# A change to a kernel

A Trainium2 kernel in raw Bass. Each change is traced through the code before it is run; then its result is given, and at the end why.

## The inputs

From the reference program:

~~~python
kernel_name = 'mk_xattn_seq_d2_seqx_r8_81db83'
~~~

The reference program's inputs, by name, type and shape:

~~~text
x: float32 [64, 64, 256]
ctx_2048: float32 [64, 64, 256]
mask_1x1xSxS2_fc1: float32 [1, 1, 64, 64]
mask_Bx1xSxS2_ff1: float32 [64, 1, 64, 64]
L0_xattn_ln1_s: float32 [256]
L0_xattn_ln1_b: float32 [256]
L0_xattn_w_qkv: float32 [256, 768]
L0_xattn_b_qkv: float32 [768]
L0_xattn_w_ao: float32 [256, 256]
L0_xattn_b_ao: float32 [256]
L0_xattn_ln2_s: float32 [256]
L0_xattn_ln2_b: float32 [256]
L0_xattn_w_q: float32 [256, 256]
L0_xattn_b_q: float32 [256]
L0_xattn_w_kv: float32 [256, 512]
L0_xattn_b_kv: float32 [512]
L0_xattn_w_co: float32 [256, 256]
L0_xattn_b_co: float32 [256]
L0_xattn_ln3_s: float32 [256]
L0_xattn_ln3_b: float32 [256]
L0_xattn_w1: float32 [256, 1024]
L0_xattn_b1: float32 [1024]
L0_xattn_w2: float32 [1024, 256]
L0_xattn_b2: float32 [256]
L1_xattn_ln1_w: float32 [256]
L1_xattn_ln1_b: float32 [256]
L1_xattn_ln2_w: float32 [256]
L1_xattn_ln2_b: float32 [256]
L1_xattn_maa_x: float32 [256]
L1_xattn_maa_w1: float32 [256, 160]
L1_xattn_maa_w2: float32 [5, 32, 256]
L1_xattn_maa_stack: float32 [1, 5, 256]
L1_xattn_time_decay: float32 [256]
L1_xattn_td_w1: float32 [256, 64]
L1_xattn_td_w2: float32 [64, 256]
L1_xattn_u: float32 [32, 8, 1]
L1_xattn_Wr: float32 [256, 256]
L1_xattn_Wk: float32 [256, 256]
L1_xattn_Wv: float32 [256, 256]
L1_xattn_Wg: float32 [256, 256]
L1_xattn_Wo: float32 [256, 256]
L1_xattn_gn_w: float32 [256]
L1_xattn_gn_b: float32 [256]
L1_xattn_ffn_maa_k: float32 [256]
L1_xattn_ffn_maa_r: float32 [256]
L1_xattn_Wfk: float32 [256, 256]
L1_xattn_Wfr: float32 [256, 256]
L1_xattn_Wfv: float32 [256, 256]
~~~

## The kernel

This version passes the check below. Parts that the changes do not touch are left out, as marked.

~~~python
import concourse.bass as bass
from concourse import mybir
from contextlib import ExitStack
import numpy as np
FP32 = mybir.dt.float32
ALU = mybir.AluOpType
ACT = mybir.ActivationFunctionType
AX = mybir.AxisListType
B, S, C = 64, 64, 256
P = 128
HALVES = C // P
TILES = B * S // P
# ... lines 13 to 18 left out
RH, RS = 32, 8
HPH = RH // HALVES
DM, DD, NMIX = 32, 64, 5
# ... lines 22 to 36 left out
def semaphores(nc, ctx, *names):
    return [ctx.enter_context(nc.semaphore(n)) for n in names]
def col(core, name, i):
    return core.cols[:, COLS[name][0] + i:COLS[name][0] + i + 1]
# ... lines 41 to 45 left out
    core.loads = {
        "tables": [(core.cols[:, :], dram["cols"]), (core.ident[:, :], dram["ident"]),
                   (core.parity[:, :, :], dram["parity"]), (core.self_mask[:, :], dram["self_mask"])],
        "qkv": [whole["w_qkv"]],
        "self": [*bias_rows, whole["w_ao"]],
        "cross": [(core.cross_mask[:, :], dram["cross_mask"]), whole["w_q"], whole["w_kv"], whole["w_co"]],
# ... lines 52 to 59 left out
    core.load_counts = {phase: 16 * len(group) for phase, group in core.loads.items()}
def attention(core, ctx):
    nc = core.nc
    LN_S, LN_B = ("ln1_s", "ln2_s"), ("ln1_b", "ln2_b")
    B_K, B_V = ("b_k_self", "b_k_cross"), ("b_v_self", "b_v_cross")
# ... lines 65 to 76 left out
    def sb(name, shape):
        return ctx.enter_context(nc.sbuf_tensor(f"att_{name}", shape, FP32))
# ... lines 79 to 112 left out
    def there(k, t):
        return not isinstance(t, int) or 0 <= k * TILES + t < ALL
# ... lines 115 to 168 left out
    def gpsimd_part(pool):
        def add_bias(k, t):
# ... lines 171 to 173 left out
            nc.gpsimd.tensor_tensor(xt, xt, core.rows[:, k, :], ALU.add).then_inc(bias_added, 1)
        def add_mask(k, t, u, half):
            bias = core.cross_bias[:, ds(t, S)] if k else core.self_bias[:, :]
# ... lines 177 to 182 left out
            nc.gpsimd.tensor_tensor(zs, zs, bias.unsqueeze(1).to_broadcast([P, PAIRS, S]),
                                    ALU.add).then_inc(biased, 1)
# ... lines 185 to 200 left out
        nc.gpsimd.memset(core.maa_w2b[:, :, :], 0.0).then_inc(zeroed, 1)
        nc.gpsimd.memset(core.td_w2[:, :, :], 0.0).then_inc(zeroed, 1)
# ... lines 203 to 206 left out
    def tensor_part(pe):
        def attend(k, t, u):
# ... lines 209 to 215 left out
            for pair in range(PAIRS):
                for e in range(2):
                    keys = slice(e * S, (e + 1) * S)
                    for b in range(BPT):
                        rows = slice(b * S, (b + 1) * S)
# ... lines 221 to 223 left out
        def transpose_probs(k, t, u):
# ... lines 225 to 229 left out
            for pair in range(PAIRS):
                for b in range(BPT):
                    rows = slice(b * S, (b + 1) * S)
# ... lines 233 to 235 left out
        def score(k, t):
# ... lines 237 to 243 left out
            for half in range(HALVES):
                for g in range(4):
                    rows = slice(32 * g, 32 * (g + 1))
# ... lines 247 to 337 left out
    def scalar_part(act):
        def invert_deviations(i):
# ... lines 340 to 343 left out
            nc.scalar.activation(core.norm_tmp[:, 0, part], core.norm_tmp[:, 2, part], ACT.Ln,
                                 bias=core.eps[:, :]).then_inc(logged, 1)
            act.wait_ge(logged, i + 1)
            nc.scalar.activation(core.rstd[:, part], core.norm_tmp[:, 0, part], ACT.Exp, scale=-0.5).then_inc(rstd_ready, 1)
        def normalise(k, t, u):
# ... lines 349 to 355 left out
            nc.scalar.activation(xn[:, u % 2, :], core.x[:, ds(t, C)], ACT.Identity, scale=core.rstd[:, ds(t, 1)],
                                 bias=core.neg_mean[:, ds(t, 1)]).then_inc(xn_ready, 1)
# ... lines 358 to 385 left out
        def exps(k, t, u):
# ... lines 387 to 389 left out
            for half in range(HALVES):
                act.wait_ge(shifted, HALVES * n + half + 1)
                nc.scalar.activation(probs[:, u % 2, half * 4:(half + 1) * 4, :].rearrange("p r k -> p (r k)"),
                                     z[:, u % 2, half, :], ACT.Exp).then_inc(probs_ready, 1)
# ... lines 394 to 401 left out
        def copy_heads(k, t):
# ... lines 403 to 406 left out
            for half in range(HALVES):
                last = nc.scalar.activation(headsT[:, half, :], hh[:, half * P:(half + 1) * P], ACT.Identity,
                                            bias=col(core, B_V[k], half))
# ... lines 410 to 438 left out
    def vector_part(dve, prepare):
# ... lines 440 to 451 left out
        def spreads(i):
# ... lines 453 to 458 left out
            nc.vector.tensor_tensor(a, m2_even[:, part], m2_odd[:, part], ALU.add)
            nc.vector.tensor_tensor(b, mean_even[:, part], mean_odd[:, part], ALU.subtract)
            nc.vector.tensor_tensor(core.neg_mean[:, part], mean_even[:, part], mean_odd[:, part],
                                    ALU.add).then_inc(norm_step, 1)
        def variances(i):
            part = slice(*LN_PARTS[i])
            a, b, c = (core.norm_tmp[:, j, part] for j in range(3))
            dve.wait_ge(norm_step, 3 * i + 1)
            nc.vector.tensor_tensor(b, b, b, ALU.mult).then_inc(norm_step, 1)
            dve.wait_ge(norm_step, 3 * i + 2)
            nc.vector.tensor_scalar(b, b, 0.25, None, ALU.mult).then_inc(norm_step, 1)
            dve.wait_ge(norm_step, 3 * i + 3)
            nc.vector.scalar_tensor_tensor(out=c, in0=a, scalar=1.0 / C, in1=b, op0=ALU.mult,
                                           op1=ALU.add).then_inc(var_ready, 1)
        def shifts(i):
            part = slice(*LN_PARTS[i])
            dve.wait_ge(rstd_ready, i + 1)
            nc.vector.scalar_tensor_tensor(out=core.neg_mean[:, part], in0=core.neg_mean[:, part], scalar=-0.5,
                                           in1=core.rstd[:, part], op0=ALU.mult, op1=ALU.mult).then_inc(norm_ready, 1)
        def apply_mask(k, t, u):
# ... lines 479 to 483 left out
            for half in range(HALVES):
                nc.vector.tensor_tensor(
                    z[:, u % 2, half, :].rearrange("p (g e k) -> p g e k", g=4, e=2),
                    scores[:, :, half * P:(half + 1) * P].rearrange("p g (e k) -> p g e k", e=2),
                    mask.unsqueeze(1).unsqueeze(1).to_broadcast([P, 4, 2, S]), ALU.mult).then_inc(masked, 1)
# ... lines 489 to 493 left out
        def pad_keys(k, t):
# ... lines 495 to 498 left out
            for half in range(HALVES):
                last = nc.vector.scalar_tensor_tensor(
# ... lines 501 to 503 left out
                    scalar=col(core, B_K[k], half),
                    in1=core.parity[:, :, :].unsqueeze(3).to_broadcast([P, 2, BPT, S]), op0=ALU.add, op1=ALU.mult)
            last.then_inc(k_copied, 1)
        def divide(k, t):
# ... lines 508 to 514 left out
            nc.vector.tensor_tensor(
                heads[:, :].rearrange("p (r e d) -> p e r d", e=2, d=HD), outs[:, :, :, 0:HD],
                recip[:, :].rearrange("p (e r) -> p e r", e=2).unsqueeze(3).to_broadcast([P, 2, PAIRS, HD]),
                ALU.mult).then_inc(heads_ready, 1)
        def add_residual(k, t):
# ... lines 520 to 523 left out
            nc.vector.tensor_tensor(xt, proj[:, 0:C], xt, ALU.add).then_inc(x_ready, 1)
            dve.wait_ge(x_ready, n + 1)
            nc.vector.bn_stats(core.stats[:, ds(t, 6)], xt).then_inc(stats_ready, 1)
        def cross_masks():
            dve.wait_ge(core.loaded["cross"], core.load_counts["cross"])
            nc.vector.tensor_scalar(core.cross_bias[:, :], core.cross_mask[:, :], -1.0, MASKED, ALU.add,
                                    ALU.mult).then_inc(masks_set, 1)
# ... lines 531 to 566 left out
        for k, kind in enumerate(("self", "cross")):
# ... lines 568 to 570 left out
        nc.vector.tensor_scalar(core.self_bias[:, :], core.self_mask[:, :], -1.0, MASKED, ALU.add,
                                ALU.mult).then_inc(masks_set, 1)
# ... lines 573 to 582 left out
MIX = (1, 2, 0, 3, 4)
NW, NV, NK, NR, NG = range(NMIX)
CH = 2
RT = CH * P
RB = RT // S
# ... lines 588 to 601 left out
def late_phase(core, out):
    nc = core.nc
    w = core.w
    with ExitStack() as ctx:
        def sb(name, shape):
            return ctx.enter_context(nc.sbuf_tensor(f"late_{name}", shape, FP32))
# ... lines 608 to 617 left out
        xa = sb("xa", [P, HALVES, RB, S + 1])
        sx = sb("sx", [P, HALVES, RB, S])
        xin = sb("xin", [P, HALVES, RT])
        mixer_a = sb("mixer_a", [P, RT])
        mixer_b = sb("mixer_b", [P, P])
        mixed = sb("mixed", [P, 2, HALVES, RT])
        xm = [*(sb(f"xm{i}", [P, HALVES, RT])[:, :, :] for i in range(2)),
              core.shared[:, 13328:13840].rearrange("p (h t) -> p h t", h=HALVES)]
        decay_in = sb("decay_in", [P, P])
        decay_exp = sb("decay_exp", [P, HALVES * RB, S])
# ... lines 628 to 633 left out
        wT = sb("wT", [P, 2, HALVES, JG, RB, S])
        bonus = core.shared[:, 17936:18448].rearrange("p (a b) -> p a b", b=256)
        u_sum = core.rows[:, 0, :].rearrange("p (h n) -> p h n", h=HALVES)
        bonus_v = core.shared[:, 11792:12816].rearrange("p (a b) -> p a b", b=512)
        st = core.shared[:, 0:4096].rearrange("p (a b c d) -> p a b c d", b=2, c=4, d=64)
        o = core.shared[:, 15376:15888]
        centred = core.shared[:, 13840:14352]
        squares = core.shared[:, 14352:14864]
        mean = sb("mean", [P, CH * RH])
        on = core.shared[:, 12816:13328]
# ... lines 644 to 649 stand in the diff
        ch_relu = core.shared[:, 11280:11792]
        hidden = hT[:, :, :].rearrange("p h t -> p (h t)")
        ch_xk, ch_xr = (hidden[:, i * 2 * HALVES * RT:(i + 1) * 2 * HALVES * RT].rearrange("p (u h t) -> p u h t", u=2, h=HALVES)
                        for i in range(2))
        ch_kk, ch_rr = (core.weights["w1"][:, i * 2 * HALVES * RT:(i + 1) * 2 * HALVES * RT].rearrange("p (u n) -> p u n", u=2)
                        for i in range(2))
# ... lines 656 to 667 left out
        names = ("gxn_ready gxnT_ready gln_ready up_ready gelu_ready down_ready mlp_bias mlp_x run_stats_ready moments_ready "
                 "logged rstd_ready shift_ready "
                 "xn_ready xnT_ready xa_ready u_ready sx_ready xin_ready mixer_ready mixer_tanh mix_ready mixed_ready "
                 "xm_ready decay_ready decay_tanh proj_ready copied gate_ready gate_done decay_expd w_ready "
# ... lines 672 to 675 left out
        (gxn_ready, gxnT_ready, gln_ready, up_ready, gelu_ready, down_ready, mlp_bias, mlp_x, run_stats_ready, moments_ready,
         logged, rstd_ready, shift_ready,
         xn_ready, xnT_ready, xa_ready, u_ready, sx_ready, xin_ready, mixer_ready, mixer_tanh, mix_ready, mixed_ready,
         xm_ready, decay_ready, decay_tanh, proj_ready, copied, gate_ready, gate_done, decay_expd, w_ready,
# ... lines 680 to 682 left out
        ch_names = ("xn_ready xnT_ready xc_ready sx_ready mixed_ready key_ready relu_ready kk_ready recept_ready rr_ready "
# ... lines 684 to 696 left out
        def there(r):
            return not isinstance(r, int) or 0 <= r < RUNS
# ... lines 699 to 749 left out
        def _(pool):
            att.gpsimd(pool)
            def add_mlp_bias(g):
                pool.wait_ge(gxn_ready, g + 1)
                xs = core.x[:, ds(g, CH * C)].rearrange("p (j c) -> p j c", j=CH)
                nc.gpsimd.tensor_tensor(xs, xs, core.rows[:, 2, :].unsqueeze(1).to_broadcast([P, CH, C]),
                                        ALU.add).then_inc(mlp_bias, 1)
            def step_back(r):
                pool.wait_ge(xa_ready, r + 1)
                if later(r):
                    pool.wait_ge(mixed_ready, r * NMIX)
                nc.gpsimd.tensor_tensor(sx[:, :, :, :].rearrange("p h b t -> p (h b) t"),
# ... lines 762 to 764 left out
            def make_bonus(r, u):
# ... lines 766 to 768 left out
                nc.gpsimd.tensor_tensor(bonus[:, :, :], rT[:, u, :, :],
                                        kT[:, u, :, :, :].rearrange("p h b t -> p h (b t)"),
                                        ALU.mult).then_inc(bonus_ready, 1)
            def mix(r, m):
                pool.wait_ge(mixed_ready, r * NMIX + m + 1)
                if m >= XM:
                    pool.wait_ge(proj_ready, r * NMIX + m - XM + 1)
                nc.gpsimd.tensor_tensor(
                    xm[m % XM].rearrange("p h (b t) -> p (h b) t", t=S),
                    mixed[:, m % 2, :, :].rearrange("p h (b t) -> p (h b) t", t=S),
                    xa[:, :, :, 1:S + 1].rearrange("p h b t -> p (h b) t"), ALU.add).then_inc(xm_ready, 1)
            def read(r, u, n):
# ... lines 781 to 783 left out
                nc.gpsimd.tensor_tensor(states, states, rT[:, u, half, :].unsqueeze(1).to_broadcast([P, JG, RT]),
                                        ALU.mult).then_inc(pool_read_ready, 1)
            def scale(r):
# ... lines 787 to 790 left out
                nc.gpsimd.tensor_tensor((on_last if is_last(r) else on)[:, :].rearrange("p (c j h) -> p c j h", c=CH, j=RS),
                                        (centred_last if is_last(r) else centred)[:, :].rearrange("p (c j h) -> p c j h", c=CH, j=RS),
                                        heads.unsqueeze(2).to_broadcast([P, CH, RS, RH]), ALU.mult).then_inc(on_ready, 1)
            def body(s, u):
# ... lines 795 to 798 left out
                for n in range(GROUPS_R):
# ... lines 800 to 805 left out
                    if n >= 3 and there(s + 1):
                        mix(s + 1, n - 3)
# ... lines 808 to 835 left out
        def _(pe):
# ... lines 837 to 846 left out
            def up(g, q):
# ... lines 848 to 854 left out
                bank = (mlp, proj)[q % 2]
                for h in (2 * q, 2 * q + 1):
                    for kb in range(HALVES):
                        last = nc.tensor.matmul(bank[:, (h % 2) * RT:(h % 2 + 1) * RT], w["w1"][:, kb, h * P:(h + 1) * P],
# ... lines 859 to 869 left out
            def transpose(r):
                pe.wait_ge(xn_ready, r + 1)
                if later(r):
                    pe.wait_ge(decay_expd, r)
                for half in range(HALVES):
                    for c in range(CH):
                        a = half * RT + c * P
                        last = nc.tensor.transpose(small[:, a:a + P], xn[:, c, half * P:(half + 1) * P], core.ident[:, :])
                last.then_inc(xnT_ready, 1)
            def mixer(r):
                pe.wait_ge(xin_ready, r + 1)
                for kb in range(HALVES):
                    nc.tensor.matmul(small[:, 0:RT], w["maa_w1"][:, kb, 0:P], xin[:, kb, :],
                                     start=(kb == 0), stop=(kb == HALVES - 1))
                for kb in range(HALVES):
                    for c in range(CH):
                        last = nc.tensor.matmul(small[c * DD:c * DD + DM, RT:RT + P], w["maa_w1"][:, kb, P:P + DM],
                                                xin[:, kb, c * P:(c + 1) * P], start=(kb == 0), stop=(kb == HALVES - 1))
                last.then_inc(mixer_ready, 1)
            def mix_pair(r, m):
# ... lines 890 to 897 left out
                else:
                    pe.wait_ge(mixed_ready, r * NMIX + m)
                for half in range(HALVES):
                    for k, bank in ((m, even), (m + 1, odd)):
                        rows = slice(MIX[k] * DM, (MIX[k] + 1) * DM)
                        last = nc.tensor.matmul(bank[:, half * RT:(half + 1) * RT],
                                                core.maa_w2a[rows, half * P:(half + 1) * P], mixer_a[rows, :],
                                                start=True, stop=True)
# ... lines 906 to 917 stand in the diff
                if m == NW:
                    pe.wait_ge(gelu_ready, runs_by(r + 3) * HIDDEN)
                    for kb in range(HALVES):
                        for c in range(CH):
                            last = nc.tensor.matmul(proj[c * DD:(c + 1) * DD, 0:P], w["td_w1"][:, kb, :],
                                                    xm[m % XM][:, kb, c * P:(c + 1) * P],
# ... lines 924 to 937 left out
                bank = {NV: proj, NK: k_bank, NR: r_bank, NG: proj}[m]
                for half in range(HALVES):
                    for kb in range(HALVES):
                        last = nc.tensor.matmul(bank[:, half * RT:(half + 1) * RT], w[name][:, kb, half * P:(half + 1) * P],
                                                xm[m % XM][:, kb, :], start=(kb == 0), stop=(kb == HALVES - 1))
                last.then_inc(proj_ready, 1)
            def decay(r):
# ... lines 945 to 955 stand in the diff
                pe.wait_ge(u_ready, 1)
                if later(r - 1):
                    pe.wait_ge(y_ready, r - 1)
                else:
                    pe.wait_ge(mixed_ready, (r + 1) * NMIX)
                for half in range(HALVES):
                    last = nc.tensor.matmul(even[:, 0:RT], u_sum[:, half, :], bonus[:, half, :],
                                            start=(half == 0), stop=(half == HALVES - 1))
                last.then_inc(bonus_sum_ready, 1)
            def sum_heads(r, q):
# ... lines 966 to 972 left out
                for jl in range(JQ):
                    rows = slice(jl * RH, (jl + 1) * RH)
                    states = st[:, q * PER_SUM + jl // JG, jl % JG, :, :].rearrange("p b t -> p (b t)")
                    last = nc.tensor.matmul(o_bank[rows, jq * RT:(jq + 1) * RT], core.head_sum[:, half, 0:RH], states,
                                            start=(half == 0), stop=(half == HALVES - 1))
                last.then_inc(summed, 1)
            def transpose_o(r):
# ... lines 980 to 983 left out
                for c in range(CH):
                    for jq in range(HALVES):
                        a = c * C + jq * P
                        last = nc.tensor.transpose(small[:, a:a + P], o[:, jq * RT + c * P:jq * RT + (c + 1) * P],
                                                   core.ident[:, :])
                last.then_inc(oT_ready, 1)
            def transpose_on(r):
                pe.wait_ge(on_ready, r + 1)
                pe.wait_ge(mixed_ready, runs_by(r + 3) * NMIX)
                if is_last(r):
                    pe.wait_ge(y_ready, r)
                for half in range(HALVES):
                    for c in range(CH):
                        a = half * RT + c * P
                        last = nc.tensor.transpose(even[:, a:a + P], (on_last if is_last(r) else on)[:, c * C + half * P:c * C + (half + 1) * P],
                                                   core.ident[:, :])
                last.then_inc(onT_ready, 1)
            def project_out(r):
                pe.wait_ge(y_ready, r + 1)
                for c in range(CH):
                    for kb in range(HALVES):
                        a = kb * RT + c * P
                        last = nc.tensor.matmul(odd[:, c * C:(c + 1) * C], yT[:, a:a + P], w["WoT"][:, kb, :],
                                                start=(kb == 0), stop=(kb == HALVES - 1))
                last.then_inc(out_ready, 1)
            def body(s, u):
                old, now, mixing, norm, mlp_run = there(s - 1), there(s), there(s + 1), there(s + 2), there(s + 3)
                if now:
                    project(s, NR)
                if mlp_run:
                    mlp_transpose(s + 3)
                if there(s - 2):
                    transpose_on(s - 2)
                if early(s - 1):
                    ch_values(early_run(s - 1, 1), 1)
                if now:
# ... lines 1020 to 1030 stand in the diff
                    mixer(s + 1)
                if mlp_run:
                    up(s + 3, 0)
                    up(s + 3, 1)
                if mixing:
                    mix_pair(s + 1, 0)
# ... lines 1037 to 1046 left out
                    mix_pair(s + 1, 2)
                    project(s + 1, NW)
                if now:
                    sum_heads(s, 0)
                    sum_heads(s, 1)
                if early(s):
# ... lines 1053 to 1062 stand in the diff
                if mlp_run:
                    down(s + 3, 1)
                if s_is(s, RUNS - 1):
                    ch_transpose(EARLY, 0)
                if early(s):
                    ch_keys(early_run(s, 1), 1)
                if mlp_run:
# ... lines 1070 to 1197 left out
        def _(act):
            exps, copy_probs, copy_heads, invert_attention = att.scalar(act)
            def mlp_normalise(g):
# ... lines 1201 to 1203 left out
                for c in range(CH):
                    t = g * CH + c
                    last = nc.scalar.activation(gxn[:, c, :], core.x[:, ds(t, C)], ACT.Identity,
                                                scale=core.rstd[:, ds(t, 1)], bias=core.neg_mean[:, ds(t, 1)])
                last.then_inc(gxn_ready, 1)
            def mlp_copy_in(g):
# ... lines 1210 to 1212 left out
                for half in range(HALVES):
                    last = nc.scalar.activation(glnT[:, half, :], mlp[:, half * RT:(half + 1) * RT], ACT.Identity,
                                                scale=col(core, "ln3_s", half), bias=col(core, "ln3_b", half))
                last.then_inc(gln_ready, 1)
            def gelu(g, q):
# ... lines 1218 to 1220 left out
                for h in (2 * q, 2 * q + 1):
                    nc.scalar.activation(hT[:, h, :], (mlp, proj)[q % 2][:, (h % 2) * RT:(h % 2 + 1) * RT],
                                         ACT.Gelu_apprx_tanh, bias=col(core, "b1", h)).then_inc(gelu_ready, 1)
            def normalise(r):
# ... lines 1225 to 1231 left out
                for c in range(CH):
                    t = r * CH + c
                    last = nc.scalar.activation(xn[:, c, :], core.x[:, ds(t, C)], ACT.Identity,
                                                scale=rstd[:, c:c + 1], bias=shift[:, c:c + 1])
                last.then_inc(xn_ready, 1)
            def copy_in(r):
                act.wait_ge(xnT_ready, r + 1)
                if later(r):
                    act.wait_ge(xm_ready, r * NMIX)
                for half in range(HALVES):
                    last = nc.scalar.activation(xa[:, half, :, 1:S + 1],
                                                small[:, half * RT:(half + 1) * RT].rearrange("p (b t) -> p b t", t=S),
                                                ACT.Identity, scale=col(core, "r_ln1_w", half),
                                                bias=col(core, "r_ln1_b", half))
                last = nc.scalar.activation(xa[:, :, :, 0], core.state_rows[:, 1, :, ds(r, RB)], ACT.Copy)
                last.then_inc(xa_ready, 1)
            def mixer(r):
                act.wait_ge(mixer_ready, r + 1)
                nc.scalar.activation(mixer_a[:, :], small[:, 0:RT], ACT.Tanh)
                for c in range(CH):
                    rows = slice(c * DD, c * DD + DM)
                    last = nc.scalar.activation(mixer_b[rows, :], small[rows, RT:RT + P], ACT.Tanh)
                last.then_inc(mixer_tanh, 1)
            def copy(r, u, m):
                act.wait_ge(proj_ready, r * NMIX + m + 1)
                if m == NW:
                    nc.scalar.activation(decay_in[:, :], proj[:, 0:P], ACT.Tanh).then_inc(decay_tanh, 1)
# ... lines 1259 to 1264 left out
                    nc.scalar.activation(rT[:, u, :, :].rearrange("p h t -> p (h t)"), r_bank, ACT.Copy).then_inc(copied, 1)
                else:
                    if later(r - 1):
                        act.wait_ge(bonus_v_ready, r - 1)
                        act.wait_ge(v_written, 16 * JQ * (r - 1))
                    nc.scalar.activation(vT[:, u, :, :].rearrange("p c n -> p (c n)"), proj, ACT.Copy).then_inc(copied, 1)
# ... lines 1271 to 1279 stand in the diff
                for half in range(HALVES):
                    last = nc.scalar.activation(
                        wT[:, u, half, :, :, 1:S],
                        decay_exp[:, half * RB:(half + 1) * RB, 0:S - 1].unsqueeze(1).to_broadcast([P, JG, RB, S - 1]),
                        ACT.Exp, scale=-1.0)
                last.then_inc(w_ready, 1)
            def set_states(r, q):
# ... lines 1287 to 1289 left out
                nc.scalar.activation(
                    st[:, q * PER_SUM:(q + 1) * PER_SUM, :, :, 0].rearrange("p n j b -> p (n j) b"),
                    core.state0[:, half * RS + j0:half * RS + j0 + JQ, ds(r, RB)], ACT.Copy).then_inc(first_states, 1)
# ... lines 1293 to 1301 left out
            def copy_on(r):
                act.wait_ge(onT_ready, r + 1)
                for half in range(HALVES):
                    last = nc.scalar.activation(even[:, half * RT:(half + 1) * RT], even[:, half * RT:(half + 1) * RT],
                                                ACT.Identity, scale=col(core, "gn_w", half), bias=col(core, "gn_b", half))
                last.then_inc(onT_copied, 1)
            def invert_deviations(s):
# ... lines 1309 to 1314 left out
                nc.scalar.activation(log_var[:, :], moments[:, CH:CH + CH + CH * RH], ACT.Ln,
                                     bias=core.eps[:, :]).then_inc(logged, 1)
                act.wait_ge(logged, s + 3)
                nc.scalar.activation(rstd[:, :], log_var[:, :], ACT.Exp, scale=-0.5).then_inc(rstd_ready, 1)
            def invert_heads(r):
# ... lines 1320 to 1325 left out
                nc.scalar.activation(log, src, ACT.Ln, bias=core.eps[:, :]).then_inc(logged, 1)
                act.wait_ge(logged, r + 4)
                nc.scalar.activation(dst, log, ACT.Exp, scale=-0.5).then_inc(rstd_ready, 1)
            def ch_invert(i):
                part = slice(*NORMS[i])
                act.wait_ge(norm_var, i + 1)
                act.wait_ge(gxn_ready, RUNS)
                nc.scalar.activation(core.norm_tmp[:, 0, part], core.norm_tmp[:, 2, part], ACT.Ln,
                                     bias=core.eps[:, :]).then_inc(norm_logged, 1)
                act.wait_ge(norm_logged, i + 1)
                nc.scalar.activation(core.rstd[:, part], core.norm_tmp[:, 0, part], ACT.Exp, scale=-0.5).then_inc(norm_rstd, 1)
            def ch_normalise(r, u):
# ... lines 1338 to 1340 left out
                for c in range(CH):
                    t = r * CH + c
                    last = nc.scalar.activation(ch_xn[:, u, c, :], core.x[:, ds(t, C)], ACT.Identity,
                                                scale=core.rstd[:, ds(t, 1)], bias=core.neg_mean[:, ds(t, 1)])
                last.then_inc(ch_xn_ready, 1)
            def ch_copy_in(r, u):
# ... lines 1347 to 1349 left out
                for half in range(HALVES):
                    nc.scalar.activation(ch_xc[:, u, half, :, 1:S + 1],
                                         ch_bank("tr", r)[:, half * RT:(half + 1) * RT].rearrange("p (b t) -> p b t", t=S),
                                         ACT.Identity, scale=col(core, "r_ln2_w", half), bias=col(core, "r_ln2_b", half))
                nc.scalar.activation(ch_xc[:, u, :, :, 0], core.state_rows[:, 0, :, ds(r, RB)],
# ... lines 1355 to 1381 left out
            def body(s, u):
# ... lines 1383 to 1424 left out
                if there(s + 1):
                    decay(s + 1)
# ... lines 1427 to 1511 left out
        def _(dve):
            def prepare():
                dve.wait_ge(core.loaded["recurrent"], core.load_counts["recurrent"])
                nc.vector.memset(mixer_b[:, :], 0.0).then_inc(mixer_cleared, 1)
# ... lines 1516 to 1518 left out
                for half in range(HALVES):
                    last = nc.vector.tensor_scalar(u_sum[:, half, :], core.head_sum[:, half, :], col(core, "u", half), None,
                                                   ALU.mult)
                last.then_inc(u_ready, 1)
            attention_residual, divide, spreads, variances, shifts = att.vector(dve, prepare)
            def mlp_residual(g):
# ... lines 1525 to 1527 left out
                nc.vector.tensor_tensor(xs, mlp, xs, ALU.add).then_inc(mlp_x, 1)
            def mlp_moments(g):
# ... lines 1530 to 1541 left out
                nc.vector.tensor_scalar(neg_mean[:, :], moments[:, 0:CH], -1.0, None, ALU.mult).then_inc(moments_ready, 1)
            def mixer_input(r):
# ... lines 1544 to 1546 left out
                for half in range(HALVES):
                    last = nc.vector.scalar_tensor_tensor(
                        out=xin[:, half, :].rearrange("p (b t) -> p b t", t=S), in0=sx[:, half, :, :],
                        scalar=col(core, "maa_x", half), in1=xa[:, half, :, 1:S + 1], op0=ALU.mult, op1=ALU.add)
                last.then_inc(xin_ready, 1)
            def mix(r, m):
# ... lines 1553 to 1563 stand in the diff
                if later(r - 1):
                    dve.wait_ge(y_ready, r - 1)
                nc.vector.scalar_tensor_tensor(out=gates[:, u, :], in0=gate_tanh[:, :], scalar=1.0, in1=proj,
                                               op0=ALU.add, op1=ALU.mult).then_inc(gate_done, 1)
            def key_values(r, n):
                half, j0 = group(n)
# ... lines 1570 to 1574 left out
                nc.vector.tensor_tensor(
# ... lines 1576 to 1579 left out
                    .unsqueeze(1).to_broadcast([P, JG, RB, S - 1]),
                    ALU.mult).then_inc(kv_ready, 1)
            def scan(r, u, n):
# ... lines 1583 to 1587 left out
                nc.vector.tensor_tensor_scan(states, wT[:, u, half, :, :, :].rearrange("p j b t -> p (j b t)"), states,
                                             0.0, ALU.mult, ALU.add).then_inc(scanned, 1)
            def read(r, u, n):
# ... lines 1591 to 1597 left out
                nc.vector.tensor_tensor(states, states, r_bank[:, half * RT:(half + 1) * RT].unsqueeze(1).to_broadcast([P, JG, RT]),
                                        ALU.mult).then_inc(read_ready, 1)
            def add_bonus(r, u):
# ... lines 1601 to 1604 left out
                nc.vector.tensor_tensor(
                    bonus_v[:, u, :].rearrange("p (q t) -> p q t", q=HALVES), vT[:, u, :, :],
                    even[:, 0:RT].unsqueeze(1).to_broadcast([P, HALVES, RT]), ALU.mult).then_inc(bonus_v_ready, 1)
            def add_heads(r, u):
# ... lines 1609 to 1612 left out
                nc.vector.tensor_tensor(o[:, :], o_bank, bonus_v[:, u, :], ALU.add).then_inc(o_copied, 1)
            def centre(r, u):
                dve.wait_ge(oT_ready, r + 1)
                nc.vector.tensor_reduce(out=mean[:, :].rearrange("p (c h) -> p c h", c=CH),
                                        in_=small.rearrange("p (c j h) -> p c h j", c=CH, j=RS),
                                        op=ALU.add, axis=AX.X).then_inc(mean_ready, 1)
# ... lines 1619 to 1621 left out
                for c in range(CH):
                    last = nc.vector.scalar_tensor_tensor(
                        out=(centred_last if is_last(r) else centred)[:, c * C:(c + 1) * C].rearrange("p (j h) -> p j h", j=RS),
                        in0=mean[:, c * RH:(c + 1) * RH].unsqueeze(1).to_broadcast([P, RS, RH]), scalar=-1.0 / RS,
                        in1=small[:, c * C:(c + 1) * C].rearrange("p (j h) -> p j h", j=RS), op0=ALU.mult, op1=ALU.add)
                last.then_inc(centred_ready, 1)
            def sum_squares(r):
# ... lines 1629 to 1631 left out
                nc.vector.tensor_reduce(out=(var_last if is_last(r) else moments[:, 2 * CH:]).rearrange("p (c h) -> p c h", c=CH),
                                        in_=(squares_last if is_last(r) else squares)[:, :].rearrange("p (c j h) -> p c h j", c=CH, j=RS),
                                        op=ALU.add, axis=AX.X).then_inc(var_ready, 1)
            def apply_gate(r, u):
# ... lines 1636 to 1638 left out
                nc.vector.scalar_tensor_tensor(out=yT[:, :], in0=even, scalar=0.5, in1=gates[:, u, :], op0=ALU.mult,
                                               op1=ALU.mult).then_inc(y_ready, 1)
            def add_residual(r):
                dve.wait_ge(out_ready, r + 1)
                xs = core.x[:, ds(r, CH * C)]
                nc.vector.tensor_tensor(xs, odd, xs, ALU.add).then_inc(x_ready, 1)
# ... lines 1645 to 1649 left out
            def ch_variances(i):
                part = slice(*NORMS[i])
# ... lines 1652 to 1656 left out
                nc.vector.tensor_tensor(a, m2_even, m2_odd, ALU.add)
                nc.vector.tensor_tensor(b, mean_even, mean_odd, ALU.subtract)
                nc.vector.tensor_tensor(core.neg_mean[:, part], mean_even, mean_odd, ALU.add).then_inc(norm_step, 1)
                dve.wait_ge(norm_step, 3 * i + 1)
                nc.vector.tensor_tensor(b, b, b, ALU.mult).then_inc(norm_step, 1)
                dve.wait_ge(norm_step, 3 * i + 2)
                nc.vector.tensor_scalar(b, b, 0.25, None, ALU.mult).then_inc(norm_step, 1)
                dve.wait_ge(norm_step, 3 * i + 3)
                nc.vector.scalar_tensor_tensor(out=c, in0=a, scalar=1.0 / C, in1=b, op0=ALU.mult,
                                               op1=ALU.add).then_inc(norm_var, 1)
            def ch_shifts(i):
                part = slice(*NORMS[i])
                dve.wait_ge(norm_rstd, i + 1)
                nc.vector.scalar_tensor_tensor(out=core.neg_mean[:, part], in0=core.neg_mean[:, part], scalar=-0.5,
                                               in1=core.rstd[:, part], op0=ALU.mult, op1=ALU.mult).then_inc(norm_ready, 1)
            def ch_mix(r, u):
# ... lines 1673 to 1678 left out
                for half in range(HALVES):
                    for dst, name in ((ch_xk, "ffn_maa_k"), (ch_xr, "ffn_maa_r")):
                        last = nc.vector.scalar_tensor_tensor(
                            out=dst[:, u, half, :].rearrange("p (b t) -> p b t", t=S), in0=ch_sx[:, u, half, :, :],
                            scalar=col(core, name, half), in1=ch_xc[:, u, half, :, 1:S + 1], op0=ALU.mult, op1=ALU.add)
                last.then_inc(ch_mixed_ready, 1)
            def ch_finish(r, u):
                dve.wait_ge(ch_value_ready, r + 1)
                dve.wait_ge(ch_rr_ready, r + 1)
                nc.vector.scalar_tensor_tensor(out=ch_rr[:, u, :], in0=ch_rr[:, u, :], scalar=1.0, in1=ch_bank("value", r),
                                               op0=ALU.add, op1=ALU.mult).then_inc(ch_rv_ready, 1)
                dve.wait_ge(ch_rv_ready, r + 1)
                xs = core.x[:, ds(r, CH * C)]
                nc.vector.scalar_tensor_tensor(out=xs, in0=ch_rr[:, u, :], scalar=0.5, in1=xs, op0=ALU.mult,
                                               op1=ALU.add).then_inc(ch_out_ready, 1)
# ... lines 1694 to 1697 left out
            def body(s, u):
# ... lines 1699 to 1704 left out
                for n in range(GROUPS_R):
# ... lines 1706 to 1733 left out
                    if n == 3 and there(s + 1):
                        mix(s + 1, 0)
                        mix(s + 1, 1)
                    if n == 3 and there(s - 2) and not s_is(s, RUNS - 1):
                        make_stats(s - 2)
                    if s_is(s, RUNS - 4) and n == 4:
                        ch_variances(0)
                    if n == 4:
                        if there(s - 1) and not s_is(s, RUNS - 1):
# ... lines 1743 to 1759 stand in the diff
            dve.wait_ge(moments_cleared, 1)
            for t in range(end - 2, end + 1):
                attention_residual(1, t - 1)
                divide(1, t)
            mlp_residual(0)
            attention_residual(1, end)
# ... lines 1766 to 1800 left out
SECOND_WEIGHTS = {"maa_w1": (2, NMIX * DM), "td_w1": (2, DD), "WrT": (2, C), "WkT": (2, C), "WvT": (2, C),
                  "WgT": (2, C), "WoT": (2, C), "WfkT": (2, C), "WfrT": (2, C), "WfvT": (2, C)}
def build(nc, dram, out):
    core = Core()
    core.nc, core.dram = nc, dram
    with ExitStack() as ctx:
        def sb(name, shape, scope=ctx):
            return scope.enter_context(nc.sbuf_tensor(name, shape, FP32))
# ... lines 1809 to 1812 left out
        core.weights, core.w = {}, {}
        core.x = sb("x", [P, TILES * C])
        core.cols = sb("cols", [P, NCOLS])
        core.ident = sb("ident", [P, P])
        core.stats = sb("stats", [P, TILES * 6])
        core.norm_tmp = sb("norm_tmp", [P, 3, TILES])
        core.neg_mean = sb("neg_mean", [P, TILES])
        core.rstd = sb("rstd", [P, TILES])
        core.eps = sb("eps", [P, 1])
        core.psum = ctx.enter_context(nc.psum_tensor("psum", [P, 8 * 512], FP32))
        core.banks = [core.psum[:, i * 512:(i + 1) * 512] for i in range(8)]
        core.head_sum = sb("head_sum", [P, HALVES, P])
        core.maa_w2a, core.maa_w2b = sb("maa_w2a", [P, C]), sb("maa_w2b", [P, CH, C])
        core.td_w2 = sb("td_w2", [P, CH, C])
        core.state_rows = sb("state_rows", [P, 2, HALVES, B])
        core.state0 = sb("state0", [P, HALVES * RS, B])
        core.rows = sb("rows", [P, 3, C])
# ... lines 1830 to 1833 left out
        core.loaded = dict(zip(phases, semaphores(nc, ctx, *(f"{phase}_weights_loaded" for phase in phases))))
        core.v_rows = nc.dram_tensor("v_rows", [HALVES, RH, JQ, RT], FP32, kind="Internal").ap()
        core.shared = sb("shared", [P, 19472])
        core.cross_mask, core.cross_bias = core.shared[:, 4096:6144], core.shared[:, 6144:8192]
        core.parity = sb("parity", [P, 2, BPT])
        core.q_bias = sb("q_bias", [P, 2, HALVES])
        core.self_mask = sb("self_mask", [P, S])
        core.self_bias = sb("self_bias", [P, S])
        core.values = core.shared[:, 16912:18000].rearrange("p (u b r d) -> p u b r d", u=4, b=BPT, r=PAIRS)
# ... lines 1843 to 1847 left out
def lay_out(inputs):
# ... lines 1849 to 1854 left out
    def rows(w):
        return np.ascontiguousarray(w.reshape(-1, P, w.shape[1]).transpose(1, 0, 2).reshape(P, -1))
    b_qkv, b_kv = a[L0 + "b_qkv"], a[L0 + "b_kv"]
    vectors = {"ln1_s": a[L0 + "ln1_s"], "ln1_b": a[L0 + "ln1_b"], "b_q_self": b_qkv[:C], "b_k_self": b_qkv[C:2 * C],
# ... lines 1859 to 1862 left out
               "maa_stack": a[L1 + "maa_stack"].reshape(-1), "time_decay": a[L1 + "time_decay"],
# ... lines 1864 to 1868 left out
    out = {
        "x": rows(a["x"].reshape(B * S, C)),
        "cols": np.ascontiguousarray(np.concatenate([per_channel(vectors[k]) for k in COLS], axis=1)),
        "rows": np.ascontiguousarray(np.stack([a[L0 + "b_ao"], a[L0 + "b_co"], a[L0 + "b2"]])),
        "enc": np.ascontiguousarray(ctx.reshape(B * S, HALVES, P).transpose(2, 1, 0)),
        "cross_mask": rows(a["mask_Bx1xSxS2_ff1"].reshape(B * S, S)),
# ... lines 1875 to 1881 left out
    out["maa_w2"] = np.ascontiguousarray(a[L1 + "maa_w2"].reshape(NMIX * DM, C))
    out["td_w2"] = np.ascontiguousarray(a[L1 + "td_w2"])
# ... lines 1884 to 1886 left out
    for k in FIRST_WEIGHTS:
        out[k] = rows(a[L0 + k])
    for k in SECOND_WEIGHTS:
# ... lines 1890 to 1892 left out
        out[k] = rows(by_value_column(w.T) if k == "WoT" else w.T) if k[0] == "W" else rows(w)
# ... lines 1894 to 1905 left out
~~~

## The check

Each version is built for the chip and then run in the instruction-level simulator with its race detector on. The run must end, and the outputs must be finite and agree with the reference within bounds. A version can fail by a data race, a semaphore race, a deadlock, NaN or inf, wrong values, a read of memory that it has not written, or a refusal by the build. The simulator fills memory that was never written with NaN and refuses most reads of bytes that still belong to an earlier tile.

## Change 1, to the kernel above

~~~diff
--- before.py
+++ after.py
@@ -644,6 +644,8 @@
         yT = core.shared[:, 14864:15376]
         small, even, odd, proj, o_bank, mlp = (core.banks[i] for i in (3, 4, 5, 2, 0, 1))
         k_bank, r_bank = core.banks[6:8]
+        decays = core.psum[:, 3 * 512:3 * 512 + 2 * 1280].rearrange("p (c n) -> p c n", c=CH)[:, :, 0:RT]
+        fifth = core.psum[:, 4 * 512:6 * 512].rearrange("p (c n) -> p c n", c=CH)[:, :, 0:RT]
         ch_xn = core.shared[:, 8192:9216].rearrange("p (a b c) -> p a b c", b=2, c=256)
         ch_xc = core.shared[:, 9216:10256].rearrange("p (a b c d) -> p a b c d", b=2, c=4, d=65)
         ch_sx = core.shared[:, 10256:11280].rearrange("p (a b c d) -> p a b c d", b=2, c=4, d=64)
@@ -906,12 +908,12 @@
                         if half == HALVES - 1:
                             last.then_inc(mix_ready, 1)
             def mix_last(r):
-                pe.wait_ge(mixed_ready, r * NMIX + NMIX - 2)
-                for half in range(HALVES):
-                    for c in range(CH):
-                        a = half * RT + c * P
-                        last = nc.tensor.matmul(even[:, a:a + P], core.maa_w2b[:, c, half * P:(half + 1) * P],
-                                                mixer_b[:, :], start=True, stop=True)
+                for half in range(HALVES):
+                    for c, bank in enumerate((even, odd)):
+                        rows = slice(c * DD, (c + 1) * DD)
+                        last = nc.tensor.matmul(bank[:, half * P:(half + 1) * P],
+                                                core.maa_w2b[rows, c, half * P:(half + 1) * P],
+                                                mixer_b[rows, :], start=True, stop=True)
                 last.then_inc(mix_ready, 1)
             def project(r, m):
                 pe.wait_ge(xm_ready, r * NMIX + m + 1)
@@ -945,11 +947,13 @@
                 pe.wait_ge(decay_tanh, r + 1)
                 if later(r - 1):
                     pe.wait_ge(centred_ready, r - 1)
-                for half in range(HALVES):
-                    for c in range(CH):
-                        a = half * RT + c * P
-                        last = nc.tensor.matmul(small[:, a:a + P], core.td_w2[:, c, half * P:(half + 1) * P],
-                                                decay_in[:, :], start=True, stop=True)
+                pe.wait_ge(mixed_ready, r * NMIX + NMIX - 1)
+                for half in range(HALVES):
+                    for c, bank in enumerate((small, odd)):
+                        rows = slice(c * DD, (c + 1) * DD)
+                        a = c * RT + half * P
+                        last = nc.tensor.matmul(bank[:, a:a + P], core.td_w2[rows, c, half * P:(half + 1) * P],
+                                                decay_in[rows, :], start=True, stop=True)
                 last.then_inc(decay_ready, 1)
             def bonus_sums(r):
                 pe.wait_ge(bonus_ready, r + 1)
@@ -1020,11 +1024,11 @@
                     project(s, NG)
                 if early(s):
                     ch_transpose(early_run(s, 0), 0)
+                if now:
+                    bonus_sums(s)
                 if old:
                     sum_heads(s - 1, 2)
                     sum_heads(s - 1, 3)
-                if now:
-                    bonus_sums(s)
                 if there(s - 2):
                     project_out(s - 2)
                 if mixing:
@@ -1053,10 +1057,10 @@
                     ch_receptances(early_run(s, 0), 0)
                 if mixing:
                     project(s + 1, NV)
-                    decay(s + 1)
                 if mlp_run:
                     down(s + 3, 0)
                 if mixing:
+                    decay(s + 1)
                     mix_last(s + 1)
                 if early(s):
                     ch_values(early_run(s, 0), 0)
@@ -1271,9 +1275,9 @@
             def decay(r):
                 act.wait_ge(decay_ready, r + 1)
                 for half in range(HALVES):
-                    last = nc.scalar.activation(decay_exp[:, half * RB:(half + 1) * RB, :].rearrange("p b t -> p (b t)"),
-                                                small[:, half * RT:(half + 1) * RT], ACT.Exp,
-                                                bias=col(core, "time_decay", half))
+                    last = nc.scalar.activation(
+                        decay_exp[:, half * RB:(half + 1) * RB, :].rearrange("p (c b) t -> p c (b t)", c=CH),
+                        decays[:, :, half * P:(half + 1) * P], ACT.Exp, bias=col(core, "time_decay", half))
                 last.then_inc(decay_expd, 1)
             def make_decays(r, u):
                 act.wait_ge(decay_expd, r + 1)
@@ -1553,11 +1557,17 @@
                 dve.wait_ge(mix_ready, r * NMIX + m + 1)
                 if later(r) or m >= 2:
                     dve.wait_ge(xm_ready, r * NMIX + m - 1)
-                for half in range(HALVES):
+                if m == NMIX - 1:
+                    dve.wait_ge(decay_expd, r + 1)
+                for half in range(HALVES):
+                    if m == NMIX - 1:
+                        products = fifth[:, :, half * P:(half + 1) * P]
+                    else:
+                        products = (even, odd)[m % 2][:, half * RT:(half + 1) * RT].rearrange("p (c t) -> p c t", c=CH)
                     last = nc.vector.scalar_tensor_tensor(
-                        out=mixed[:, m % 2, half, :], in0=(even, odd)[m % 2][:, half * RT:(half + 1) * RT],
+                        out=mixed[:, m % 2, half, :].rearrange("p (c t) -> p c t", c=CH), in0=products,
                         scalar=col(core, "maa_stack", MIX[m] * HALVES + half),
-                        in1=sx[:, half, :, :].rearrange("p b t -> p (b t)"), op0=ALU.add, op1=ALU.mult)
+                        in1=sx[:, half, :, :].rearrange("p (c b) t -> p c (b t)", c=CH), op0=ALU.add, op1=ALU.mult)
                 last.then_inc(mixed_ready, 1)
             def gate(r, u):
                 dve.wait_ge(gate_ready, r + 1)
@@ -1743,17 +1753,16 @@
                             centre(s - 1, 1 - u)
                         if there(s + 1):
                             mix(s + 1, 2)
+                            mix(s + 1, 3)
                         if early(s):
                             ch_mix(early_run(s, 1), 1)
                     if n == 5:
-                        if there(s + 1):
-                            mix(s + 1, 3)
                         if early(s):
                             ch_finish(early_run(s, 0), 0)
                         if there(s - 1) and not s_is(s, RUNS - 1):
                             sum_squares(s - 1)
-                    if n == 6 and there(s + 1):
-                        mix(s + 1, 4)
+                        if there(s + 1):
+                            mix(s + 1, 4)
                     if n == 7 and s_is(s, RUNS - 1):
                         ch_mix(EARLY, 0)
             end = TILES - 1
~~~

### Trace

1. Diff inventory, in order.
   - New PSUM views `decays` and `fifth`.
   - `mix_last(r)`: the `mixed_ready` wait is removed; 64-row matmuls into `even` and `odd`.
   - PE `decay(r)`: gains a `mixed_ready` wait; 64-row matmuls into `small` and `odd`.
   - `bonus_sums(s)` moves ahead of `sum_heads(s - 1, 2)`.
   - `decay(s + 1)` moves after `down(s + 3, 0)`, directly before `mix_last(s + 1)`.
   - ACT `decay` reads `decays` in two-block form.
   - DVE `mix`: m = 4 reads `fifth` and waits on `decay_expd`; other m are re-viewed.
   - DVE `body`: `mix(s+1, 3)` moves to n == 4, `mix(s+1, 4)` to n == 5.

2. View addresses. `decays` starts at column 1536 with block pitch 1280 and keeps 256. Block 0 is 1536..1791, bank 3 columns 0..255. Block 1 is 2816..3071, bank 5 columns 256..511. The slice ends at 1536 + 2560 = 4096, inside PSUM. `fifth` has pitch 512: bank 4 columns 0..255 and bank 5 columns 0..255. Since `small, even, odd` are banks 3, 4, 5, both views touch `odd`, at disjoint columns.

3. Do writers match readers? `a = c * RT + half * P` gives `small` 0 and 128, `odd` 256 and 384. `decays[:, c, half*P:...]` for half = 1, c = 1 is bank 5 columns 384..511, which is that matmul's block. `mix_last` writes `bank[:, half * P:(half + 1) * P]`, and `fifth[:, c, half*P:...]` names the same bytes. Every byte read is written under its own name.

4. Does the shorter contraction lose terms? For c = 0, rows 0..63; for c = 1, rows 64..127. `mixer_b` is written at rows `c*DD .. c*DD+DM` and the rest cleared by `memset(mixer_b...)`; `maa_w2b` and `td_w2` are memset to 0. The old form used 128 rows with one token block per c, consistent with block-diagonal weights; the weight DMA lines are left out. On that reading the dropped products are zeros. Starts 0 and 64 are legal quadrant starts.

5. Row tiles. The Trainium skill's PSUM page says TensorE writes from different row tiles must not hit one bank together. In `mix_last` c = 0 goes only to `even` and c = 1 only to `odd`; in `decay` c = 0 only to `small`, c = 1 only to `odd`. From the end of `decay` into `mix_last`, `odd` is always fed by rows 64..127. No two row tiles share a bank here. `start=True` clears bits, not data, so `mix_last` does not destroy the decay half of `odd`.

6. Which waits went with the removed line? The old `mix_last` needed `mixed_ready >= 5r + 3`, freeing `even` after mix 2. Now `decay(r)`, ahead of it on PE, waits for 5r + 4, so both mix 2 (`even`) and mix 3 (`odd`) have been read. For r = 0 that is 4, for r = 5 it is 29. `odd` is free for both writers as regards DVE's reads.

7. Could the new waits form a cycle? `decay(r)` needs mix 3, which needs `mix_ready` 5r + 4 from `mix_pair(s+1, 2)`, earlier on PE, and `xm_ready` 5r + 2 from Pool's mix 1 at its n = 4. Mix 4 needs Pool's mix 2 at n = 5, `mix_last`, and ACT's `decay`. `down(s+3, 0)` before `decay` adds no new gelu dependence: `project(s+1, NW)` already waits on `gelu_ready`. Left-out lines, Pool's and DVE's among them, decide whether Pool's n = 4 needs something DVE does later; no printed line shows a cycle.

8. The `bonus_sums(s)` move: it waits for `y_ready, s - 1`, fed through `transpose_on(s - 2)` issued earlier in the same body. DVE's place for `apply_gate` against `add_heads` is left out, so no cycle can be shown. Its bank, `even`, is not used by `sum_heads`, which writes `o_bank`.

9. Shapes: `decay_exp` with RB = 4 splits into c = 2, b = 2, giving [128, 2, 128] on both sides. `sx` and `mixed` split likewise. ACT and DVE may both read PSUM, and DVE has only one PSUM tensor input (`sx` is SBUF).

10. Who uses bank 5 after `decay`? PE issues `decay(s + 1)`, whose last matmul does `last.then_inc(decay_ready, 1)`; the next PE call is `mix_last(s + 1)`, which contains no wait at all. Its second and fourth matmuls write `odd[:, 0:128]` and `odd[:, 128:256]`. ACT meanwhile passes `act.wait_ge(decay_ready, r + 1)` and reads `decays`, whose second block is `odd[:, 256:512]`, over all partitions. Does anything order these? On PE, the waits for `decay_expd` are in `transpose` for a previous run's value; none stands between `decay` and `mix_last`. ACT does not wait for `mix_ready`. For r = 0: decay_ready = 1 frees ACT, while PE streams four more matmuls, two into the bank ACT reads. Nothing orders them.

11. Are disjoint columns enough? The Trainium skill's PSUM page says a TensorE write beside a ScalarE read of one bank and quadrant collides even at disjoint columns, and that guarding must be by bank. Before the change, ACT read `small` alone while `mix_last` wrote `even`, so this pair is new.

12. The DVE side of the same bank: mix 4 reads `fifth`, bank 5 included, while ACT may read `decays`. `dve.wait_ge(decay_expd, r + 1)` closes that pair. It stands on DVE only and comes after PE's writes, so it does not order PE against ACT.

13. Later reuse of `odd`: `project_out(s - 1)` in the next body follows `transpose_on(s - 1)`, whose `mixed_ready` wait covers run s + 1's mix 4, itself after `decay_expd`. That reuse is ordered. `small` keeps its wait on `decay_expd` in `transpose`.

14. Weighing. Values, shapes and byte ownership hold, and no printed line shows a deadlock. The one open fault is bank 5: `mix_last` writes unordered with ACT's read of `decays`. It recurs every run, starting with the first. The remaining doubt is whether the two overlap in a bank-level check, since the bytes are disjoint. The likely first failure is a PSUM bank conflict.

Verdict before the run: it fails with a data race (chance of passing: 30 in 100).

### Result

The version failed with a data race.

~~~text
PsumBankConflict: PSUM bank conflict (core 0): Activation READ(psum) and the earlier PE WRITE(psum) both use PSUM bank 5, partitions 0-31, and nothing orders them: the earlier instruction is PE instruction #5378 and engine Activation is only synchronized with PE instructions through #5374.
Prior Instruction I-5447 :  PE Matmult out=[dt.float32@psum_set+2688:[[4096, 128], [1, 128]]] in=[dt.float32@late_mixer_b_set+8192:[[128, 64], [1, 128]], dt.float32@maa_w2b_set+33152:[[512, 64], [1, 128]]] start_tensor_calc=True stop_tensor_calc=True tile_size=(64, 128) tile_position=(64, 0)  update:S[late_mix_ready]++1
Current Instruction I-8639 : ACT Activation wait:S[late_decay_ready]>=1 out=[dt.float32@late_decay_exp_set:[[512, 128], [1, 256]]] in=[dt.float32@psum_set+1536:[[4096, 128], [1280, 2], [1, 128]], dt.float32@cols_set+52:[[64, 128], [1, 1]], 1, 0] func=ActivationFunctionType.Exp 
~~~

## Trying a fix

Step 10 found this. PE #5378, writing at column 2688, is the fourth matmul of `mix_last`; Activation's read of `decays` from 1536 with pitch 1280 is synchronized only through #5374. `late_decay_ready` precedes those writes, so `mix_last` must wait for `decay_expd`.

~~~diff
--- before.py
+++ after.py
@@ -909,4 +909,5 @@
                             last.then_inc(mix_ready, 1)
             def mix_last(r):
+                pe.wait_ge(decay_expd, r + 1)
                 for half in range(HALVES):
                     for c, bank in enumerate((even, odd)):
~~~

The increment of `decay_expd` follows both of Activation's reads of `decays`, so all four matmuls now come after them. Those reads need only `decay(r)`, issued earlier on PE. The new risk is a cycle if left-out Activation lines before its `decay` need later PE work, and the moved `bonus_sums` or `mix` calls may hide a second fault. A pass is likelier than either. Chance of passing: 80 in 100.

The patched version passed the check.

The run confirms that the wait on `decay_expd` closes the pair on bank 5 and, with the left-out lines in place, makes no cycle. It cures the fault; the patched version was not run on a chip. It gives up the overlap of `mix_last`, and of PE's later work, with ACT's reads of `decays`. The first matmul, into `even`, needs no such wait: the wait could stand just before the first write to `odd`.

## Why change 1 failed

The rule works by bank and quadrant, not by address; it comes from the message and from the Trainium skill's PSUM page. In the earlier passing kernel ACT's `decay` read only `small` (bank 3) while `mix_last` wrote `even` (bank 4), so the missing wait did no harm.

On a chip. The harm would come when the accesses overlap: the skill page reports PSUM_COLLISION and mostly wrong reads even at disjoint columns; this kernel on a chip is not run.

The trace in hindsight. Step 10 decided it, with step 11 giving the bank-level rule; both hold. The doubt in step 14, whether disjoint bytes of one bank count as a conflict, is settled: they do.

Step 4 rested on left-out weight loads, step 7 on left-out Pool and DVE lines, step 8 on the unseen place of `apply_gate`, and step 13 on the left-out `runs_by`. The pass of the patched version, which keeps those parts, supports them in the simulator only. Step 7 found no printed cycle, and the patched version, with the same moved mixes, ended its run.

To carry over. When a change spreads an engine's PSUM read over a second bank, check every matmul issued after the one that signals that read: any that writes the same bank and quadrant, even other columns, must be ordered against the reader. One wait ahead of several such matmuls serves them all.
